# A change to a kernel

A Trainium2 kernel in raw Bass. Each change is traced through the code before it is run; then its result is given, and at the end why.

## The inputs

From the reference program:

~~~python
kernel_name = 'mk_adj_ffn_d2_adj_r2_2b304d'
~~~

The reference program's inputs, by name, type and shape:

~~~text
x: float32 [8192, 128]
adj: int32 [8192, 8192]
L0_gnn_W: float32 [128, 128]
L0_gnn_a: float32 [256, 1]
L0_ffn_W_gat: float32 [128, 16]
L0_ffn_att_src: float32 [4, 4]
L0_ffn_att_dst: float32 [4, 4]
L0_ffn_b_gat: float32 [16]
L0_ffn_ln_gamma: float32 [16]
L0_ffn_ln_beta: float32 [16]
L0_ffn_W1: float32 [4, 128, 256]
L0_ffn_b1: float32 [4, 256]
L0_ffn_W2: float32 [4, 256, 128]
L0_ffn_b2: float32 [4, 128]
L0_ffn_edge_index: int32 [2, 524288]
L1_gnn_W1: float32 [128, 128]
L1_gnn_b1: float32 [128]
L1_gnn_W2: float32 [128, 128]
L1_gnn_Ww: float32 [1, 128]
L1_gnn_bw: float32 [1]
L1_ffn_router_w: float32 [8, 128]
L1_ffn_w1: float32 [8, 341, 128]
L1_ffn_w2: float32 [8, 128, 341]
L1_ffn_w3: float32 [8, 341, 128]
~~~

## The kernel

This version passes the check below. Parts that the changes do not touch are left out, as marked.

~~~python
import math
from contextlib import ExitStack
import concourse.bass as bass
from concourse import mybir
ALU = mybir.AluOpType
ACT = mybir.ActivationFunctionType
AX = mybir.AxisListType
F32 = mybir.dt.float32
BF16 = mybir.dt.bfloat16
I32 = mybir.dt.int32
U16 = mybir.dt.uint16
U8 = mybir.dt.uint8
FP8 = mybir.dt.float8e4
P = 128
BANK = 512
# ... lines 16 to 20 left out
FLAT = 5000.0
BYTE_ONE = 2.0 ** -9
EARLY = 3
# ... lines 24 to 29 stand in the diff
    def __call__(self, ins):
        self.n += 1
        ins.then_inc(self.sem, 1)
        self.eng.wait_ge(self.sem, self.n)
class Phase:
# ... lines 35 to 44 left out
    def sbuf(self, name, shape, dtype=F32):
        return self.stack.enter_context(self.nc.sbuf_tensor(f"{self.tag}_{name}", shape, dtype))
    def psum(self, name, shape, dtype=F32):
        return self.stack.enter_context(self.nc.psum_tensor(f"{self.tag}_{name}", shape, dtype))
    def sem(self, name):
        sem = self.nc.alloc_semaphore(f"{self.tag}_{name}")
        self.taken.append(sem.num)
        return sem
    def sems(self, *names):
        return [self.sem(n) for n in names]
def norm_whole(nc, dve, step, X, Y, work, small, rsqrt_ready, sqrt_done, width):
    T = X.shape[1]
# ... lines 57 to 67 left out
def make_identity(nc, ident):
    with Phase(nc, "id") as ph:
        zeroed, made = ph.sems("zeroed", "made")
        with nc.Block() as block:
            @block.gpsimd
            def _(pool):
                nc.gpsimd.memset(ident[:], 0.0).then_inc(zeroed, 1)
                pool.wait_ge(zeroed, 1)
                nc.gpsimd.affine_select(out=ident[:], in_=ident[:], compare_op=ALU.not_equal, fill=1.0, base=0,
                                        pattern=[[-1, P]], channel_multiplier=1).then_inc(made, 1)
                pool.wait_ge(made, 1)
def project_edges(nc, ident, x, X, W_gat, att_src, att_dst, XT, tab, tab_out, rows):
    N, D = x.shape
    T = N // P
    G = T // 4
    Q = 4
    QT = T // Q
    HE = W_gat.shape[1]
    NH, NE = att_src.shape
    with Phase(nc, "pj1") as ph:
# ... lines 88 to 95 left out
        w_in, exp_ok, var_ok, sqrt_ok, rstd_ok, dve_step, y_ok = ph.sems("w_in", "exp_ok", "var_ok", "sqrt_ok", "rstd_ok", "dve_step", "y_ok")
        xt_ok, xt_out, h_ok, tab_ok = ph.sems("xt_ok", "xt_out", "h_ok", "tab_ok")
        x_in = [ph.sem(f"x_in{q}") for q in range(Q)]
        mean, var, rstd, shift = (small[:, k, :] for k in range(4))
        def quarter(q):
            return slice(q * QT, (q + 1) * QT)
        with nc.Block() as block:
# ... lines 103 to 152 left out
            def _(act):
                for q in range(Q):
                    nc.scalar.activation(E[:, quarter(q), :], X[:, quarter(q), :], ACT.Exp).then_inc(exp_ok, 1)
                for q in range(Q):
# ... lines 157 to 163 left out
                    for g in range(q * QT // 4, (q + 1) * QT // 4):
                        act.wait_ge(xt_ok, g + 1)
                        nc.scalar.copy(XT[:, 4 * g:4 * g + 4, :], PS[:, g % 4, :].rearrange("p (t d) -> p t d", t=4)).then_inc(xt_out, 1)
            @block.tensor
            def _(pe):
# ... lines 169 to 184 left out
                for g in range(G - 4, G):
                    ins = project(g)
# ... lines 187 to 198 stand in the diff
    LOGC = (rec.shape[0] // P).bit_length() - 1
    LOGF = NF.bit_length() - 1
# ... lines 201 to 203 left out
    T, D = H.shape[1], H.shape[2]
    G = T // 4
    assert T * D == 2 * CE and CE >= 4 * 4 * D
    with Phase(nc, "sort") as ph:
        partB = ph.sbuf("partB", [P, CE], BF16)
        recs = ph.sbuf("recs", [P, CE + 2 * GC, 3], I32)
        value = ph.sbuf("value", [P, P, GC], BF16)
        tri = ph.sbuf("tri", [P, P])
        ones = ph.sbuf("ones", [P, P])
        both = ph.sbuf("both", [P, 2, CE], BF16)
        partC, offC = both[:, 0, :], both[:, 1, :]
        with Phase(nc, "pack") as pk:
# ... lines 216 to 220 left out
            V = pk.sbuf("V", [P, CE])
# ... lines 222 to 229 left out
            src_in, dst_in, made, z_ok, step_p, dve_step, cnt_ok, tot_ok = pk.sems(
# ... lines 231 to 234 left out
            spare = recs[:].rearrange("p c k -> p (c k)").bitcast(F32)
            stay, word, place_no = [spare[:, k * CE:(k + 1) * CE] for k in range(3)]
            XR = partB[:].bitcast(F32)[:, 0:16 * D].rearrange("p (b t d) -> p b t d", b=4, t=4)
            HX = offB[:].bitcast(F32)[:, 0:16 * D].rearrange("p (b t d) -> p b t d", b=4, t=4)
            HG, XT = [HX[:, k] for k in range(2)], [HX[:, 2 + k] for k in range(2)]
# ... lines 240 to 250 left out
            rstd, shift = [word[:, k * T:(k + 1) * T] for k in range(2)]
# ... lines 252 to 266 left out
            BEFORE, AMID, AFTER = 13, 18, 40
# ... lines 268 to 271 left out
            ext = pk.sbuf("ext", [P, 2])
# ... lines 273 to 276 left out
            SC = pk.psum("sc", [P, BANK])
# ... lines 278 to 285 left out
            HC = CE // 2
# ... lines 287 to 290 left out
            with nc.Block() as block:
# ... lines 292 to 339 left out
                def _(dve):
# ... lines 341 to 441 left out
                    nc.vector.tensor_scalar(diag[:], ident[0:2, 0:2], ext2[:], None, ALU.mult).then_inc(diag_ok, 1)
                    step(nc.vector.memset(recs[:, CE:CE + 2 * GC, :], 0))
                    for k in range(2):
                        dve.wait_ge(h_out[k], 16 * (G // 2))
# ... lines 446 to 455 left out
                    def groups_of(k, most, width, least=1.0):
                        step(nc.vector.tensor_scalar(scr[0:1, k:k + 1], most, least, float(width - 1), ALU.max, ALU.add))
                        step(nc.vector.tensor_copy(scri[0:1, 0:1], scr[0:1, k:k + 1]))
                        step(nc.vector.tensor_scalar(ctl[0:1, k:k + 1], scri[0:1, 0:1], width.bit_length() - 1, None, ALU.arith_shift_right))
                    step(nc.vector.tensor_reduce(scr[0:1, 4:5], PS[0:1, P:2 * P], AX.X, ALU.max))
                    step(nc.vector.tensor_reduce(scr[0:1, 5:6], PS[0:1, 2 * P:3 * P], AX.X, ALU.max))
# ... lines 462 to 467 stand in the diff
                    def load(u):
                        act.dma_start(XR[:, u % 4], xv[u % G]).then_inc(x_in[u % 4], 16)
                    def empty(some):
# ... lines 471 to 494 left out
                    act.wait_ge(measured, G)
# ... lines 496 to 591 left out
        with Phase(nc, "bucket") as pb:
            OFC = [pb.sbuf(f"OFC{k}", [P, NF, GC], BF16) for k in range(2)]
            OPC = [pb.sbuf(f"OPC{k}", [P, P, GC], BF16) for k in range(2)]
# ... lines 595 to 600 left out
            some = pb.sbuf("some", [P, NF])
            held = pb.sbuf("held", [P, NF])
            most = pb.sbuf("most", [P, 2])
# ... lines 604 to 615 left out
            eaten, emptied = pb.sems("eaten", "emptied")
            raw_in = [pb.sem(f"raw_in{k}") for k in range(NRB)]
            pk_out = [pb.sem(f"pk_out{k}") for k in range(2)]
            HC = CE // 2
            HISTC = pb.psum("histc", [P, BANK])
# ... lines 621 to 627 stand in the diff
                @block.gpsimd
                def _(pool):
                    nc.gpsimd.iota(tile_no[:], pattern=[[1, NF], [0, GB]], base=0, channel_multiplier=0,
                                   allow_small_or_imprecise_dtypes=True).then_inc(made, 1)
                    nc.gpsimd.memset(empty[:, :, 0], P).then_inc(empty_ok, 1)
                    nc.gpsimd.memset(empty[:, :, 1], 0).then_inc(empty_ok, 1)
                    nc.gpsimd.memset(keep[:], 1.0).then_inc(pool_step, 1)
                    pool.wait_ge(pool_step, 1)
# ... lines 636 to 643 left out
                def _(act):
                    rows = adjacency_rows(adj)
                    def load(s):
                        u, t = divmod(s, RT)
                        act.dma_start(RAW[s % NRB][:], rows[1 + u // MORE, EARLY + u % MORE, t]).then_inc(raw_in[s % NRB], 16)
# ... lines 649 to 657 left out
                            act.wait_ge(pk_out[j % 2], 16 * (j // 2))
                        nc.scalar.copy(PKD[j % 2][:, c * KB * WORDS:(c + 1) * KB * WORDS], BP[:, u % 2, 0:KB * WORDS]).then_inc(emptied, 1)
# ... lines 660 to 665 stand in the diff
                    sp.wait_ge(rounds_ok, 1)
                    fills = sp.value_load(ctl[0:1, 4:5], min_val=1, max_val=(1 << LOGC) // (FILL * NF))
                    with sp.Fori(0, fills) as i:
                        sp.dma_start(slots[:, bass.ds(i * (FILL * NF), FILL * NF), :], empty[:]).then_inc(fill_out, 16)
                    groups = sp.value_load(ctl[0:1, 2:3], min_val=1, max_val=CE // GB)
                    with sp.Fori(0, groups) as i:
                        sp.wait_ge(placed, i + 1)
                        sp.sem_inc(passed, 1)
                        sp.dma_start(plan[:, bass.ds(i * GB, GB), :], recs[:, bass.ds(i * GB, GB), :]).then_inc(plan_out, 16)
                    filled = sp.snap(fills * 16)
                    stored = sp.snap(groups * 16 + 16)
                    sp.wait_ge(fill_out, filled)
                    sp.sem_inc(passed, 1)
# ... lines 679 to 687 stand in the diff
                    step.now(nc.vector.memset(held[:], 0.0))
                    dve.wait_ge(made, 2)
# ... lines 690 to 698 left out
                    first = dve.snap(groups * COUNT + 1)
# ... lines 700 to 711 left out
                    with dve.Fori(0, groups) as i:
                        step = LoopSteps(dve, dve_step, first + 8 + i * EDGE)
                        cols = bass.ds(i * GB, GB)
# ... lines 715 to 728 left out
                        step.now(nc.vector.tensor_tensor(recs[:, cols, 2], ri[:, 2, :], ri[:, 3, :], ALU.bitwise_or))
                        dve.sem_inc(placed, 1)
                        assert step.n == EDGE
# ... lines 732 to 738 stand in the diff
                    dve.wait_ge(held_ok, 2)
                    dve.wait_ge(rows_in, 16)
                    nc.vector.memset(H[:, :, D - 1], 1.0).then_inc(held_ok, 1)
# ... lines 742 to 748 stand in the diff
                        for u in some:
                            if u >= 2:
# ... lines 751 to 764 left out
                    with pe.Fori(0, same_groups) as i:
                        for b in range(2):
                            pe.wait_ge(same_hot, 2 * i + b + 1)
# ... lines 768 to 770 left out
                    nc.tensor.matmul(HISTC[:, 0:NF], zero[:], zero[:, 0:NF], start=False, stop=True, skip_group_check=True).then_inc(same_ok, 1)
def scatter_records(nc, pool, ph, rec, plan, ctl):
    HC = 8
# ... lines 774 to 777 left out
    ahead_in, copied, passed = ph.sem("ahead_in"), ph.sem("part_copied"), ph.sem("scat_passed")
# ... lines 779 to 781 left out
    def group(i):
        pool.wait_ge(ahead_in, i * 16 + 16)
        pool.sem_inc(passed, 1)
        for h in range(2):
# ... lines 786 to 791 left out
            if h:
                pool.dma_start(ahead[:], plan[:, bass.ds((i + 1) * GROUP, GROUP), :]).then_inc(ahead_in, 16)
# ... lines 794 to 806 left out
def one_hots_across(nc, off_hot, part_hot, value, off, part, NF, GC):
    return (nc.vector.tensor_tensor(off_hot[:], value[:, 0:NF, :], off.unsqueeze(1).to_broadcast([P, NF, GC]), ALU.is_equal),
            nc.vector.tensor_tensor(part_hot[:], value[:], part.unsqueeze(1).to_broadcast([P, P, GC]), ALU.is_equal))
def top_two(nc, step, score, left, sel, best, free):
    NE = score.shape[2]
    T = score.shape[1]
    src = score
    for k in range(2):
# ... lines 815 to 817 left out
        for e in range(NE):
            step(nc.vector.tensor_tensor(sel[k][:, :, e], sel[k][:, :, e], free, ALU.mult))
            if e < NE - 1:
                step(nc.vector.tensor_tensor(free, free, sel[k][:, :, e], ALU.subtract))
# ... lines 822 to 828 stand in the diff
    NH = HE // NE
    T = N // P
    VW = NH + HE
    CK = 16
    RG = T // CK
    MOST = rec.shape[0] // (P * T)
    rv = rec.rearrange("(p c) k -> p c k", p=P)
    D, HID = W1.shape[1], W1.shape[2]
    K = HID // P
    NG = N // BANK
# ... lines 839 to 848 stand in the diff
        levels = ph.sbuf("levels", [1, 1], I32)
        offs = ph.sbuf("offs", [1, 1], I32)
        shift = ph.sbuf("shift", [P, 1])
# ... lines 852 to 856 left out
        rc_in = [ph.sem(f"rc_in{k}") for k in range(RG)]
        with Phase(nc, "pre") as pp:
# ... lines 859 to 864 left out
            dve_step, ext_ok, turned, diag_ok, all_ok = pp.sems("dve_step", "ext_ok", "turned", "diag_ok", "all_ok")
            with nc.Block() as block:
                @block.sync
                def _(sp):
                    sp.dma_start(RC[0][:], rv[:, 0:CK, :]).then_inc(rc_in[0], 16)
# ... lines 870 to 898 left out
                def _(pe):
                    pe.wait_ge(ext_ok, 1)
                    nc.tensor.transpose(PS[0:2 * NH, 0, 0:P], ext[:], ident[:]).then_inc(turned, 1)
                    pe.wait_ge(diag_ok, 1)
                    nc.tensor.matmul(PS[:, 1, 0:2 * NH], one8[:], diag[:], start=True, stop=True).then_inc(all_ok, 1)
        with Phase(nc, "edges") as pr:
            GT = [pr.sbuf(f"GT{k}", [P, CK, TW]) for k in range(RG)]
# ... lines 906 to 909 left out
            VP = pr.sbuf("VP", [P, CK, 3, VW], BF16)
            df = pr.sbuf("df", [P, CK])
            adv = pr.sbuf("adv", [P, CK, NH])
            lim = pr.sbuf("lim", [P, CK, NH])
            most = pr.sbuf("most", [P, CK, NH])
            lg = pr.sbuf("lg", [P, CK, NH])
            z = pr.sbuf("z", [P, CK, NH])
            val = pr.sbuf("val", [P, CK, VW])
            rem = pr.sbuf("rem", [P, CK, VW])
# ... lines 919 to 921 left out
            ny = pr.sbuf("ny", [P, 2, T, NH])
            den = pr.sbuf("den", [P, T, NH])
            good = pr.sbuf("good", [P, T, NH])
# ... lines 925 to 930 stand in the diff
            b2part = pr.sbuf("b2part", [P, NE, D], BF16)
            b2s = pr.sbuf("b2s", [P, NE, GQ, D], BF16)
            oneB = pr.sbuf("oneB", [P, P], BF16)
            HH = [[YB[0][:, b * K + k, :] for k in range(K)] for b in range(2)]
            YS = [YB[1][:, e, :] for e in range(NE)]
            HP = pr.psum("hp", [P, K, BANK])
            YP = pr.psum("yp", [P, BANK])
# ... lines 938 to 943 stand in the diff
                "dve_step", "node_ok", "node_exp", "passed", "counted", "last_in", "id_ok")
            w_in, b2_clear, b2_in, b2_ok, h_ok, hid_ok, y_ok, y_used = pr.sems(
# ... lines 946 to 952 stand in the diff
            def levels_of(eng):
                return eng.value_load(levels[0:1, 0:1], min_val=1, max_val=MOST_LEVELS)
# ... lines 955 to 958 left out
            with nc.Block() as block:
                @block.sync
                def _(sp):
                    def load(first, g, k):
                        sp.wait_ge(gt_read, k + 1)
                        sp.sem_inc(passed, 1)
                        sp.dma_start(RC[g][:], rv[:, first, :]).then_inc(rc_in[g], 16)
                    sp.wait_ge(b2_clear, 1)
                    for r in range(NB2):
                        sp.dma_start(b2f[32 * r:32 * r + 1, :, :], b2.rearrange("(o e) d -> o e d", o=1)).then_inc(b2_in, 16)
                    sp.dma_start(up[:], W1.rearrange("e c h -> c e h")).then_inc(w_in, 16)
                    for k in range(K):
                        sp.dma_start(down[:, :, k, :], W2[:, k * P:(k + 1) * P, :].rearrange("e h c -> h e c")).then_inc(w_in, 16)
# ... lines 972 to 977 stand in the diff
                        sp.dma_start(par[:, k, :], v.rearrange("(o c) -> o c", o=1).to_broadcast([P, HE])).then_inc(last_in, 16)
                    before = sp.value_load(ctl[0:1, 5:6], min_val=LEAD, max_val=MOST - 1)
                    n = levels_of(sp)
                    with sp.Fori(0, n) as l:
                        off = begin(sp, l)
# ... lines 983 to 985 left out
                        end = off + before
# ... lines 987 to 989 left out
                    total = begin(sp, n)
                    sp.wait_ge(rc_in[0], total * 16 + 16)
                    sp.sem_inc(passed, 1)
                @block.gpsimd
# ... lines 994 to 999 stand in the diff
                    with pool.Fori(0, n) as l:
                        off = begin(pool, l)
                        with pool.Fori(0, rounds) as r:
                            for g in range(RG):
                                pool.wait_ge(gt_read, (off + r) * RG + g + 1)
                                pool.sem_inc(passed, 1)
                                pool.wait_ge(rc_in[g], (off + r) * 16 + 16)
                                pool.sem_inc(passed, 1)
                                for c in range(CK):
                                    if c and c % PACE == 0:
                                        pool.wait_ge(gt_in[g], (off + r) * (16 * CK) + 16 * c)
                                        pool.sem_inc(passed, 1)
                                    pool.indirect_dma_start(GT[g][:, c, :], None, tab,
                                                            bass.IndirectOffsetOnAxis(ap=RC[g][:, c, 1:2], axis=0)).then_inc(gt_in[g], 16)
                @block.vector
                def _(dve):
                    rounds = rounds_of(dve)
                    step = LoopSteps(dve, dve_step)
                    now = step.now
                    nc.vector.memset(b2f, 0.0).then_inc(b2_clear, 1)
                    nc.vector.tensor_copy(identB[:], ident[:]).then_inc(id_ok, 1)
# ... lines 1021 to 1026 stand in the diff
                        now(nc.vector.tensor_copy(df[:], RC[g][:, :, 0]))
                        now(nc.vector.tensor_tensor(OH[g][:], node_no[:].unsqueeze(1).to_broadcast([P, CK, P]),
                                                    df[:].unsqueeze(2).to_broadcast([P, CK, P]), ALU.is_equal))
                        dve.sem_inc(oh_ok, 1)
                    def gather_sums(g, seen):
                        dve.wait_ge(sc_ok, seen)
                        dve.sem_inc(passed, 1)
                        for h in range(2):
                            o = g * CK + h * HK
                            now(nc.vector.tensor_reduce(red[h][:], OUT[h][:, 0:HK * 3 * VW].rearrange("p (c k v) -> p c v k", c=HK, k=3), AX.X, ALU.add))
                            now(nc.vector.tensor_tensor(acc[:, o:o + HK, :], acc[:, o:o + HK, :], red[h][:], ALU.add))
                        dve.sem_inc(acc_ok, 1)
                    dve.wait_ge(counted, 1)
                    dve.wait_ge(rc_in[0], 16)
# ... lines 1041 to 1052 left out
                    def heads(x):
                        return x.rearrange("p c (h e) -> p c h e", h=NH)
                    def over(x):
# ... lines 1056 to 1065 stand in the diff
                        now(nc.vector.tensor_tensor(nz[:, :, 1, :], a_dst, among(lastrow[:, HE:HE + NH], T), ALU.add))
                        now(nc.vector.tensor_tensor(ny[:, 0], a_dst, among(ext[:, 0:NH], T), ALU.add))
# ... lines 1068 to 1071 left out
                        now(nc.vector.tensor_scalar(nz[:], nz[:], LEVEL, None, ALU.min))
                        dve.sem_inc(node_ok, 1)
# ... lines 1074 to 1122 stand in the diff
                        now(nc.vector.tensor_tensor(todo[:], todo[:], good[:], ALU.subtract))
                        now(nc.vector.tensor_scalar(den[:], den[:], 1e-16, None, ALU.add))
# ... lines 1125 to 1136 left out
                def _(act):
                    rounds = rounds_of(act)
                    for e in range(NE):
                        act.sem_inc(y_out[e], 16)
                    act.sem_inc(hid_ok, K)
                    act.sem_inc(y_used, 1)
                    act.sem_inc(oht_ok, 2)
                    def turned_hots(k):
                        act.wait_ge(lk_ok, k + 1)
# ... lines 1146 to 1170 left out
                    with act.Fori(0, n) as l:
                        off = begin(act, l)
# ... lines 1173 to 1197 left out
                def _(pe):
# ... lines 1199 to 1215 left out
                    def look_up(k, g):
# ... lines 1217 to 1224 left out
                        pe.wait_ge(lk_read, k + 1)
# ... lines 1226 to 1231 left out
                        ins.then_inc(lk_ok, 1)
                    def scatter(k, g):
                        pe.wait_ge(vp_ok, k + 1)
# ... lines 1235 to 1237 left out
                        for c in range(CK):
                            o = c % HK * 3 * VW
# ... lines 1240 to 1245 stand in the diff
                    pe.wait_ge(b2_ok, 1)
                    pe.wait_ge(w_in, 16 * (1 + K + NE * K))
                    n = levels_of(pe)
                    with pe.Fori(0, n) as l:
                        off = begin(pe, l)
                        with pe.Fori(0, LEAD) as r:
                            for g in range(RG):
                                k, q = (off + r) * RG + g, r * RG + g
                                u = (l * NG + q) * NE
                                slab = [q]
                                hidden(u, 0)
# ... lines 1257 to 1266 stand in the diff
                                look_up(k, g)
                                scatter(k, g)
        with Phase(nc, "nodes") as pc:
# ... lines 1270 to 1277 left out
            dve_step, var_ok, sqrt_ok, top_ok, top_exp = pc.sems("dve_step", "var_ok", "sqrt_ok", "top_ok", "top_exp")
            with nc.Block() as block:
                @block.sync
                def _(sp):
                    for j in range(len(YB)):
                        sp.dma_start(YB[j][:], y[1 + j * NE:1 + (j + 1) * NE].rearrange("e p c -> p e c")).then_inc(y_in[j], 16)
# ... lines 1284 to 1310 left out
class LoopSteps:
    def __init__(self, eng, sem, base=0):
        self.eng, self.sem, self.base, self.n = eng, sem, base, 0
    def __call__(self, ins):
        self.n += 1
        ins.then_inc(self.sem, 1)
        return self.base + self.n
    def now(self, ins):
        self.eng.wait_ge(self.sem, self(ins))
def attend_leaky(nc, adj, adjT, H, WD, srow, scol, dcol, low, levels, prop, ident, packed_adj, weights, beside):
    D = prop.shape[2]
    T = prop.shape[1] - 4
    N = T * P
# ... lines 1324 to 1333 left out
    PAIRS = 4
    V = T // 2
    JP = T // PAIRS
    VP = V // PAIRS
# ... lines 1338 to 1345 left out
    with Phase(nc, "at0") as ph:
# ... lines 1347 to 1369 left out
        start_ok, sum_ok, sum_out, mean_ok, mean_out, dve_step, passed = ph.sems(
            "start_ok", "sum_ok", "sum_out", "mean_ok", "mean_out", "dve_step", "passed")
        turned, relud, made, mult, agg_out, projected, res_out, ev_ok, exp_ok, q_ok, q_out = ph.sems(
            "turned", "relud", "made", "mult", "agg_out", "projected", "res_out", "ev_ok", "exp_ok", "q_ok", "q_out")
# ... lines 1374 to 1381 left out
        START, AT_LEVEL, IN_BODY = 2, 8, 9
# ... lines 1383 to 1618 left out
def attend_route(nc, ident, adjT, X, F, row_w, dcol, low, levels, router_w, slots, tiles):
    T, D = F.shape[1], F.shape[2]
    N = T * P
    D1 = D + 1
    QT = adjT.shape[3] // P
    JB = 8
    C = T // JB
    NQ = T // QT
    HQ = T // 4
    NBUF = 4
    GB = 2
    NE = router_w.shape[0]
# ... lines 1631 to 1634 left out
    with Phase(nc, "at1") as ph:
# ... lines 1636 to 1653 left out
        first = ph.sbuf("first", [P, QT, NE])
        again = ph.sbuf("again", [P, NE, QT])
        region = ph.sbuf("region", [P, NE])
        base = ph.sbuf("base", [P, NE])
# ... lines 1658 to 1663 left out
        both = ph.sbuf("both", [P, NE, QT])
        count = ph.sbuf("count", [P, NE, QT])
# ... lines 1666 to 1677 left out
        used, fin, dve_step, ev_ok, exp_ok, left_ok, part_ok, split_ok, passed = ph.sems(
            "used", "fin", "dve_step", "ev_ok", "exp_ok", "left_ok", "part_ok", "split_ok", "passed")
# ... lines 1680 to 1682 left out
        dest_ok, sent, all_sent, rw_in, r_ok, r_out, made, pool_step, count_ok, zeroed = ph.sems(
            "dest_ok", "sent", "all_sent", "rw_in", "r_ok", "r_out", "made", "pool_step", "count_ok", "zeroed")
# ... lines 1685 to 1687 left out
        START = 2
        ROUTE = 40
        AT_LEVEL, IN_BODY = 4 + 4 * 4, GB * (QT * 9 + ROUTE)
# ... lines 1691 to 1888 left out
                def over(x, n):
                    return x.unsqueeze(2).to_broadcast([P, QT, n])
# ... lines 1891 to 1990 left out
def experts(nc, tag, X, XT, G, hidden, up, down, gate=None, b1=None, b2=None, gates=None, out=None):
    T, D = X.shape[1], X.shape[2]
    GT = BANK // P
    NG = T // GT
    NE = G.shape[2]
    parts = hidden_parts(hidden)
    K = len(parts)
# ... lines 1998 to 2105 left out
def experts_routed(nc, ident, X, F, hidden, weights, slots, tiles, y, out):
    T, D = X.shape[1], X.shape[2]
    N = T * P
    GT = BANK // P
    B = 3
    NI = (tiles.shape[2] - B) // B
    QT = 16
    NQ = T // QT
    parts = hidden_parts(hidden)
    K = len(parts)
    MOST = slots.shape[0] - BANK
    NE, WW = weights.shape[0], weights.shape[2]
# ... lines 2118 to 2132 left out
        turned, xs_ok, h_ok, silu_ok, hid_ok, y_ok, ys_ok, meta_ok, passed, x_out = ph.sems(
            "turned", "xs_ok", "h_ok", "silu_ok", "hid_ok", "y_ok", "ys_ok", "meta_ok", "passed", "x_out")
# ... lines 2135 to 2288 left out
def combine_project(nc, ident, X, F, G, y, YB, y_in, w1, w2, w3, wts, row_w, dcol, low, levels, W1, b1, W2, Ww, bw):
    T, D = X.shape[1], X.shape[2]
    NE = G.shape[2]
# ... lines 2292 to 2297 left out
    HID = W1.shape[0]
    Q = 4
    QG, QT, QE = NG // Q, T // Q, NE1 // Q
    NT = 3
    assert NG == 2 * NY and NE1 == 8 and GQ == 4
    with Phase(nc, "cmb") as ph:
# ... lines 2304 to 2315 left out
        ext = ph.sbuf("ext", [P, 3])
# ... lines 2317 to 2322 left out
        SC = ph.psum("sc", [P, BANK])
# ... lines 2324 to 2327 left out
        p_in, rep_ok, c_ok, c_out, var_ok, sqrt_ok, rstd_ok, dve_step, f_ok, t_ok, t_out, d_ok = ph.sems(
            "p_in", "rep_ok", "c_ok", "c_out", "var_ok", "sqrt_ok", "rstd_ok", "dve_step", "f_ok", "t_ok", "t_out", "d_ok")
        ext_ok, ext_turned, diag_ok, all_ok, u_ok = ph.sems("ext_ok", "ext_turned", "diag_ok", "all_ok", "u_ok")
        mean, var, rstd, shift = (small[:, k, :] for k in range(4))
        def quarter(q):
            return slice(q * QT, (q + 1) * QT)
        with nc.Block() as block:
# ... lines 2335 to 2441 left out
            def _(dve):
# ... lines 2443 to 2493 left out
                both = SC[:, 0:2 * T].rearrange("p (t k) -> p t k", k=2)
# ... lines 2495 to 2504 left out
                nc.vector.tensor_scalar(diag[:], ident[0:3, 0:3], ext3[:], None, ALU.mult).then_inc(diag_ok, 1)
# ... lines 2506 to 2514 left out
def graph_network(nc, x, adj, L0_gnn_W, L0_gnn_a, L0_ffn_W_gat, L0_ffn_att_src, L0_ffn_att_dst, L0_ffn_b_gat,
# ... lines 2516 to 2518 left out
    N, D = x.shape
    T = N // P
    NE0, NE1 = L0_ffn_W1.shape[0], L1_ffn_w1.shape[0]
    HID1 = L1_ffn_w1.shape[1]
    NH, HE = L0_ffn_att_src.shape[0], L0_ffn_b_gat.shape[0]
    E = L0_ffn_edge_index.shape[1]
    def dram(name, shape, dtype=F32):
        return nc.dram_tensor(name, shape, dtype).ap()
    adjT = dram("adjT", (T // 4, P, T, 4 * P), U8)
# ... lines 2528 to 2533 stand in the diff
    srow = dram("srow", (N + 4 * P, 1))
    SLOT_TILES = 2 * N // BANK + NE1 - 1
# ... lines 2536 to 2538 left out
    with Phase(nc, "top") as top:
        ident = top.sbuf("ident", [P, P])
        ctl = top.sbuf("ctl", [1, 8], I32)
        repeat = top.sbuf("repeat", [P, T])
# ... lines 2543 to 2545 left out
        scol = top.sbuf("scol", [P, T])
        dcol = top.sbuf("dcol", [P, T])
# ... lines 2548 to 2554 stand in the diff
        attend_leaky(nc, adj, adjT, H, WD, srow, scol, dcol, low, levels, wide, ident, packed_adj, weights,
                     beside=lambda pool, at: scatter_records(nc, pool, at, rec, plan, ctl))
        F = H
# ... lines 2558 to 2561 left out
        with Phase(nc, "f0") as ph:
            XT = F
            rows = ph.sbuf("rows", [P, T, HE + 2 * NH])
            G = ph.sbuf("G", [P, T, NE0])
            tab_out = ph.sem("tab_out")
# ... lines 2567 to 2573 stand in the diff
        tiles = top.sbuf("tiles", [1, 2, SLOT_TILES + 3], I32)
        attend_route(nc, ident, adjT, X, F, row_w, dcol1, low1, levels1, L1_ffn_router_w, slots, tiles)
        experts_routed(nc, ident, X, F, HID1, wts, slots, tiles, y1, out)
# ... lines 2577 to 2583 left out
    for name, value in inputs.items():
# ... lines 2585 to 2591 left out
~~~

## The check

Each version is built for the chip and then run in the instruction-level simulator with its race detector on. The run must end, and the outputs must be finite and agree with the reference within bounds. A version can fail by a data race, a semaphore race, a deadlock, NaN or inf, wrong values, a read of memory that it has not written, or a refusal by the build. The simulator fills memory that was never written with NaN and refuses most reads of bytes that still belong to an earlier tile.

## Change 1, to the kernel above

~~~diff
--- before.py
+++ after.py
@@ -24,6 +24,10 @@
 TAKEN = 5
 WORDS = 32
 LEVEL = 60.0
+COUNTED = 4
+SETS = 17
+GC = 8
+HELD = SETS * COUNTED * GC
 class Chain:
     def __init__(self, eng, sem):
         self.eng, self.sem, self.n = eng, sem, 0
@@ -187,12 +191,11 @@
                 ins.then_inc(h_ok, 1)
 def adjacency_rows(adj):
     return adj.rearrange("(q t p) (c w) -> q c t p w", t=4, p=P, w=CW)
-def sort_and_project(nc, ident, edge_index, N, rec, plan, ctl, repeat,
+def sort_and_project(nc, ident, edge_index, N, rec, plan, ctl, repeat, classes,
                      x, W, a, H, stored_rows, WD, srow, scol, dcol, low, levels, adj, packed_adj, weights):
     E = edge_index.shape[1]
     CE = E // P
     NF = N // P
-    GC = 8
     GB = 64
     TRASH = 2 * N
     LOGP = P.bit_length() - 1
@@ -462,6 +465,7 @@
                     groups_of(0, scr[0:1, 4:5], 2 * GC, 2 * GC + 1.0)
                     groups_of(2, scr[0:1, 4:5], GB)
                     groups_of(3, scr[0:1, 5:6], GC)
+                    step(nc.vector.tensor_scalar(ctl[0:1, 3:4], ctl[0:1, 3:4], float(HELD // GC), 1.0, ALU.subtract, ALU.max))
                 @block.scalar
                 def _(act):
                     xv = x.rearrange("(g t p) d -> g p t d", p=P, t=4)
@@ -621,7 +625,8 @@
             BASE = pb.psum("base", [P, 2, BANK])
             same_hot, same_counted, same_ok, zero_ok, made, cleared, empty_ok, dve_step, held_ok, base_ok, rounds_ok, placed = pb.sems(
                 "same_hot", "same_counted", "same_ok", "zero_ok", "made", "cleared", "empty_ok", "dve_step", "held_ok", "base_ok", "rounds_ok", "placed")
-            fill_out, plan_out, pool_step, rows_in, passed = pb.sems("fill_out", "plan_out", "pool_step", "rows_in", "passed")
+            fill_out, plan_out, pool_step, rows_in, passed, classes_out = pb.sems(
+                "fill_out", "plan_out", "pool_step", "rows_in", "passed", "classes_out")
             COUNT, EDGE = 3, 13
             slots = rec.rearrange("(p c) k -> p c k", p=P)
             with nc.Block() as block:
@@ -660,6 +665,8 @@
                 @block.sync
                 def _(sp):
                     sp.dma_start(H[:], stored_rows).then_inc(rows_in, 16)
+                    for k in range(2):
+                        sp.dma_start(classes[:, k], both[:, k, :].rearrange("p (b c) -> p b c", b=2)[:, :, 0:HELD]).then_inc(classes_out, 16)
                     sp.wait_ge(cleared, 1)
                     sp.dma_start(plan[:, CE:CE + 2 * GC, :], recs[:, CE:CE + 2 * GC, :]).then_inc(plan_out, 16)
                     sp.wait_ge(empty_ok, 2)
@@ -679,9 +686,10 @@
                     sp.wait_ge(plan_out, stored)
                     sp.sem_inc(passed, 1)
                     sp.wait_ge(rows_in, 16)
+                    sp.wait_ge(classes_out, 32)
                 @block.vector
                 def _(dve):
-                    same_groups = dve.value_load(ctl[0:1, 3:4], min_val=1, max_val=HC // GC)
+                    same_groups = dve.value_load(ctl[0:1, 3:4], min_val=1, max_val=(HC - HELD) // GC)
                     groups = dve.value_load(ctl[0:1, 2:3], min_val=1, max_val=CE // GB)
                     nc.vector.memset(zero[:], 0.0).then_inc(zero_ok, 1)
                     step = LoopSteps(dve, dve_step)
@@ -732,7 +740,7 @@
                     with dve.Fori(0, same_groups) as i:
                         for b in range(2):
                             dve.wait_ge(same_counted, 2 * i + b + 1)
-                            cols = bass.ds(i * GC + b * HC, GC)
+                            cols = bass.ds(i * GC + b * HC + HELD, GC)
                             one_hots_across(nc, OFC[b], OPC[b], value, offC[:, cols], partC[:, cols], NF, GC)[1].then_inc(same_hot, 1)
                     dve.wait_ge(same_ok, 1)
                     nc.vector.tensor_copy(repeat[:], HISTC[:, 0:NF]).then_inc(held_ok, 1)
@@ -742,7 +750,7 @@
                     dve.wait_ge(held_ok, 3)
                 @block.tensor
                 def _(pe):
-                    same_groups = pe.value_load(ctl[0:1, 3:4], min_val=1, max_val=HC // GC)
+                    same_groups = pe.value_load(ctl[0:1, 3:4], min_val=1, max_val=(HC - HELD) // GC)
                     pe.wait_ge(zero_ok, 1)
                     nc.tensor.matmul(HISTC[:, 0:NF], zero[:], zero[:, 0:NF], start=True, stop=False, skip_group_check=True).then_inc(same_counted, 2)
                     def pack(some):
@@ -822,7 +830,7 @@
         if k == 0:
             step(nc.vector.scalar_tensor_tensor(out=left, in0=sel[0], scalar=-LOW, in1=score, op0=ALU.mult, op1=ALU.add))
             src = left
-def edge_gates(nc, ident, rec, tab, tab_out, rows, ctl, repeat, b_gat, ln_gamma, ln_beta, G, XT, W1, b1, W2, b2, y, YB, y_in):
+def edge_gates(nc, ident, rec, tab, tab_out, rows, ctl, repeat, classes, b_gat, ln_gamma, ln_beta, G, XT, W1, b1, W2, b2, y, YB, y_in):
     N, TW = tab.shape
     NE = G.shape[2]
     HE = b_gat.shape[0]
@@ -839,10 +847,12 @@
     GQ = BANK // P
     NB2 = 3
     LEAD = NG // RG
+    PAIRS = 2 * COUNTED
+    SOON = 3
     HK = CK // 2
     PACE = 4
     a_src, a_dst = rows[:, :, HE:HE + NH], rows[:, :, HE + NH:TW]
-    assert HID == K * P and K == 2 and NE == 4 and RG == 4 and LEAD == 4
+    assert HID == K * P and K == 2 and NE == 4 and RG == 4 and LEAD == 4 and SETS == LEAD * RG + 1
     with Phase(nc, "gat") as ph:
         near = ph.sbuf("near", [P, T, 3 * NH], BF16)
         ext = ph.sbuf("ext", [P, 2 * NH])
@@ -925,6 +935,12 @@
             A = YB[2][:].rearrange("p e (c w) -> p (e c w)", c=4).rearrange("p (k t e) -> p k t e", k=2, t=T)
             b2f = YB[3][:, 0, :].rearrange("p (e d) -> p e d", e=NE)
             b2lo = YB[3][:, 1:3, :].rearrange("p k (e d) -> p k e d", e=NE)
+            total = pr.sbuf("total", [P, T])
+            spare = [YB[k][:].rearrange("p e c -> p (e c)").bitcast(BF16) for k in range(4, 8)]
+            kept = spare[0][:, 0:4 * HELD].rearrange("p (k b c) -> p k b c", k=2, b=2)
+            value = spare[0][:, 4 * HELD:4 * HELD + P * GC].rearrange("p (v c) -> p v c", c=GC)
+            OPC = [spare[1 + n // 4][:, n % 4 * P * GC:(n % 4 + 1) * P * GC].rearrange("p (v c) -> p v c", c=GC) for n in range(PAIRS)]
+            OFC = [spare[3][:, n * T * GC:(n + 1) * T * GC].rearrange("p (v c) -> p v c", c=GC) for n in range(PAIRS)]
             up = pr.sbuf("up", [P, NE, HID])
             down = pr.sbuf("down", [P, NE, K, D])
             b1col = pr.sbuf("b1col", [P, NE, K])
@@ -938,6 +954,9 @@
             TB = [pr.psum(f"tb{h}", [P, HK * P], BF16) for h in range(2)]
             LK = pr.psum("lk", [P, BANK])
             OUT = [pr.psum(f"out{h}", [P, BANK]) for h in range(2)]
+            HIST = LK[:, BANK - T:BANK]
+            classes_in, value_ok, same_hot, same_ok, same_read = pr.sems(
+                "classes_in", "value_ok", "same_hot", "same_ok", "same_read")
             level_ok, oh_ok, turned, oht_ok, lk_ok, lk_read, z_ok, w_ok, gt_read, vp_ok, sc_ok, acc_ok = pr.sems(
                 "level_ok", "oh_ok", "turned", "oht_ok", "lk_ok", "lk_read", "z_ok", "w_ok", "gt_read", "vp_ok", "sc_ok", "acc_ok")
             dve_step, node_ok, node_exp, passed, counted, last_in, id_ok = pr.sems(
@@ -946,7 +965,8 @@
                 "w_in", "b2_clear", "b2_in", "b2_ok", "h_ok", "hid_ok", "y_ok", "y_used")
             y_out = [pr.sem(f"y_out{e}") for e in range(NE)]
             gt_in = [pr.sem(f"gt_in{k}") for k in range(RG)]
-            START, IN_CHUNK, AHEAD, AT_END = 11, 20, 13, 12
+            START, IN_CHUNK, AHEAD, AMID, AT_END = 11, 20, 10, 5, 12
+            IN_LEAD, IN_LEVEL = IN_CHUNK + 1, AHEAD + LEAD * RG + AMID + AT_END
             far = 1 << 21
             def rounds_of(eng):
                 return eng.value_load(ctl[0:1, 1:2], min_val=LEAD + 1, max_val=MOST)
@@ -972,6 +992,7 @@
                     for e in range(NE):
                         for k in range(K):
                             sp.dma_start(b1col[:, e, k:k + 1], b1[e, k * P:(k + 1) * P].rearrange("(h o) -> h o", o=1)).then_inc(w_in, 16)
+                    sp.dma_start(kept, classes).then_inc(classes_in, 16)
                     sp.wait_ge(tab_out, 16)
                     sp.dma_start(lastrow[:], tab[N - 1:N, :].to_broadcast([P, TW])).then_inc(last_in, 16)
                     for k, v in enumerate((b_gat, ln_gamma, ln_beta)):
@@ -994,6 +1015,8 @@
                 def _(pool):
                     nc.gpsimd.iota(node_no[:], pattern=[[1, P]], base=0, channel_multiplier=0,
                                    allow_small_or_imprecise_dtypes=True).then_inc(counted, 1)
+                    nc.gpsimd.iota(value, pattern=[[1, P], [0, GC]], base=0, channel_multiplier=0,
+                                   allow_small_or_imprecise_dtypes=True).then_inc(value_ok, 1)
                     pool.wait_ge(tab_out, 16)
                     rounds = rounds_of(pool)
                     n = levels_of(pool)
@@ -1021,6 +1044,7 @@
                     now(nc.vector.memset(acc[:], 0.0))
                     dve.sem_inc(gt_read, RG)
                     dve.sem_inc(lk_read, 1)
+                    dve.sem_inc(same_read, 1)
                     dve.sem_inc(acc_ok, 1)
                     dve.sem_inc(level_ok, 1)
                     def one_hots(g):
@@ -1056,10 +1080,59 @@
                         return x.unsqueeze(3).to_broadcast([P, x.shape[1], NH, NE])
                     def among(x, n):
                         return x.unsqueeze(1).to_broadcast([P, n, x.shape[1]])
+                    def count_hots(some, j):
+                        for n in some:
+                            cols = bass.ds(j * (COUNTED * GC) + n // 2 * GC, GC)
+                            ins = one_hots_across(nc, OFC[n], OPC[n], value, kept[:, 1, n % 2, cols], kept[:, 0, n % 2, cols], T, GC)[1]
+                        if PAIRS - 1 in some:
+                            ins.then_inc(same_hot, 1)
+                    def add_counts(j):
+                        dve.wait_ge(same_ok, j + 1)
+                        dve.sem_inc(passed, 1)
+                        now(nc.vector.tensor_tensor(total[:], total[:], HIST, ALU.add))
+                        dve.sem_inc(same_read, 1)
+                    def chunk(r, g, l, counting):
+                        k = (off + r) * RG + g
+                        dve.wait_ge(lk_ok, k + 2)
+                        dve.sem_inc(passed, 1)
+                        now(nc.vector.tensor_reduce(adv[:], LK[:, 0:CK * 3 * NH].rearrange("p (c k h) -> p c h k", c=CK, k=3), AX.X, ALU.add))
+                        dve.sem_inc(lk_read, 1)
+                        now(nc.vector.tensor_tensor(lim[:], adv[:], among(ext[:, 0:NH], CK), ALU.add))
+                        now(nc.vector.scalar_tensor_tensor(out=most[:], in0=lim[:], scalar=0.2, in1=lim[:], op0=ALU.mult, op1=ALU.max))
+                        now(nc.vector.tensor_scalar(most[:], most[:], shift[:], None, ALU.subtract))
+                        dve.wait_ge(gt_in[g], (off + r) * (16 * CK) + 16 * CK)
+                        dve.sem_inc(passed, 1)
+                        now(nc.vector.tensor_tensor(lg[:], GT[g][:, :, HE:HE + NH], adv[:], ALU.add))
+                        now(nc.vector.scalar_tensor_tensor(out=z[:], in0=lg[:], scalar=0.2, in1=lg[:], op0=ALU.mult, op1=ALU.max))
+                        now(nc.vector.tensor_tensor(z[:], z[:], most[:], ALU.subtract))
+                        now(nc.vector.tensor_scalar(z[:], z[:], LEVEL, None, ALU.min))
+                        dve.sem_inc(z_ok, 1)
+                        dve.wait_ge(rc_in[(g + 1) % RG], (off + r) * 16 + (16 if g + 1 < RG else 32))
+                        dve.sem_inc(passed, 1)
+                        one_hots((g + 1) % RG)
+                        dve.wait_ge(w_ok, k + 1)
+                        dve.sem_inc(passed, 1)
+                        now(nc.vector.tensor_tensor(heads(val[:, :, NH:VW]), heads(GT[g][:, :, 0:HE]), over(val[:, :, 0:NH]), ALU.mult))
+                        dve.sem_inc(gt_read, 1)
+                        now(nc.vector.tensor_copy(VP[:, :, 0, :], val[:]))
+                        now(nc.vector.tensor_tensor(rem[:], val[:], VP[:, :, 0, :], ALU.subtract))
+                        now(nc.vector.tensor_copy(VP[:, :, 1, :], rem[:]))
+                        now(nc.vector.tensor_tensor(rem[:], rem[:], VP[:, :, 1, :], ALU.subtract))
+                        now(nc.vector.tensor_copy(VP[:, :, 2, :], rem[:]))
+                        dve.sem_inc(vp_ok, 1)
+                        if counting:
+                            add_counts(l * SETS + r * RG + g)
+                            count_hots(range(SOON), r * RG + g + 1)
+                        gather_sums(g, k + 1)
+                        if counting:
+                            count_hots(range(SOON, PAIRS), r * RG + g + 1)
+                    dve.wait_ge(classes_in, 16)
+                    dve.wait_ge(value_ok, 1)
                     n = levels_of(dve)
                     with dve.Fori(0, n) as l:
                         off = begin(dve, l)
-                        step = LoopSteps(dve, dve_step, START + off * (RG * IN_CHUNK) + l * (AHEAD + AT_END))
+                        first = START + off * (RG * IN_CHUNK) + l * IN_LEVEL
+                        step = LoopSteps(dve, dve_step, first)
                         now = step.now
                         dve.wait_ge(last_in, 64)
                         now(nc.vector.tensor_tensor(nz[:, :, 0, :], a_src, a_dst, ALU.add))
@@ -1074,49 +1147,34 @@
                         dve.wait_ge(node_exp, l + 1)
                         dve.sem_inc(passed, 1)
                         own, twin = nz[:, :, 0, :], nz[:, :, 1, :]
-                        now(nc.vector.tensor_tensor(twin, twin, repeat[:].unsqueeze(2).to_broadcast([P, T, NH]), ALU.mult))
+                        now(nc.vector.tensor_copy(total[:], repeat[:]))
+                        now(nc.vector.tensor_tensor(heads(A[:, 0]), heads(rows[:, :, 0:HE]), over(own), ALU.mult))
+                        count_hots(range(PAIRS), 0)
+                        assert step.n == AHEAD, step.n
+                        dve.sem_inc(passed, 1)
+                        with dve.Fori(0, LEAD) as r:
+                            step = LoopSteps(dve, dve_step, first + AHEAD + r * (RG * IN_LEAD))
+                            now = step.now
+                            for g in range(RG):
+                                chunk(r, g, l, True)
+                            assert step.n == RG * IN_LEAD, step.n
+                        step = LoopSteps(dve, dve_step, first + AHEAD + LEAD * RG * IN_LEAD)
+                        now = step.now
+                        add_counts(l * SETS + SETS - 1)
+                        now(nc.vector.tensor_tensor(twin, twin, total[:].unsqueeze(2).to_broadcast([P, T, NH]), ALU.mult))
                         now(nc.vector.tensor_tensor(den[:], own, twin, ALU.add))
-                        now(nc.vector.tensor_tensor(heads(A[:, 0]), heads(rows[:, :, 0:HE]), over(own), ALU.mult))
                         now(nc.vector.tensor_tensor(heads(A[:, 1]), over(twin), heads(among(lastrow[:, 0:HE], T)), ALU.mult))
                         now(nc.vector.tensor_tensor(A[:, 0], A[:, 0], A[:, 1], ALU.add))
-                        assert step.n == AHEAD, step.n
+                        assert step.n == AMID, step.n
                         dve.sem_inc(passed, 1)
-                        with dve.Fori(0, rounds) as r:
-                            step = LoopSteps(dve, dve_step, START + AHEAD + (off + r) * (RG * IN_CHUNK) + l * (AHEAD + AT_END))
+                        with dve.Fori(LEAD, rounds) as r:
+                            step = LoopSteps(dve, dve_step, first + AHEAD + LEAD * RG + AMID + r * (RG * IN_CHUNK))
                             now = step.now
                             for g in range(RG):
-                                k = (off + r) * RG + g
-                                dve.wait_ge(lk_ok, k + 2)
-                                dve.sem_inc(passed, 1)
-                                now(nc.vector.tensor_reduce(adv[:], LK[:, 0:CK * 3 * NH].rearrange("p (c k h) -> p c h k", c=CK, k=3), AX.X, ALU.add))
-                                dve.sem_inc(lk_read, 1)
-                                now(nc.vector.tensor_tensor(lim[:], adv[:], among(ext[:, 0:NH], CK), ALU.add))
-                                now(nc.vector.scalar_tensor_tensor(out=most[:], in0=lim[:], scalar=0.2, in1=lim[:], op0=ALU.mult, op1=ALU.max))
-                                now(nc.vector.tensor_scalar(most[:], most[:], shift[:], None, ALU.subtract))
-                                dve.wait_ge(gt_in[g], (off + r) * (16 * CK) + 16 * CK)
-                                dve.sem_inc(passed, 1)
-                                now(nc.vector.tensor_tensor(lg[:], GT[g][:, :, HE:HE + NH], adv[:], ALU.add))
-                                now(nc.vector.scalar_tensor_tensor(out=z[:], in0=lg[:], scalar=0.2, in1=lg[:], op0=ALU.mult, op1=ALU.max))
-                                now(nc.vector.tensor_tensor(z[:], z[:], most[:], ALU.subtract))
-                                now(nc.vector.tensor_scalar(z[:], z[:], LEVEL, None, ALU.min))
-                                dve.sem_inc(z_ok, 1)
-                                dve.wait_ge(rc_in[(g + 1) % RG], (off + r) * 16 + (16 if g + 1 < RG else 32))
-                                dve.sem_inc(passed, 1)
-                                one_hots((g + 1) % RG)
-                                dve.wait_ge(w_ok, k + 1)
-                                dve.sem_inc(passed, 1)
-                                now(nc.vector.tensor_tensor(heads(val[:, :, NH:VW]), heads(GT[g][:, :, 0:HE]), over(val[:, :, 0:NH]), ALU.mult))
-                                dve.sem_inc(gt_read, 1)
-                                now(nc.vector.tensor_copy(VP[:, :, 0, :], val[:]))
-                                now(nc.vector.tensor_tensor(rem[:], val[:], VP[:, :, 0, :], ALU.subtract))
-                                now(nc.vector.tensor_copy(VP[:, :, 1, :], rem[:]))
-                                now(nc.vector.tensor_tensor(rem[:], rem[:], VP[:, :, 1, :], ALU.subtract))
-                                now(nc.vector.tensor_copy(VP[:, :, 2, :], rem[:]))
-                                dve.sem_inc(vp_ok, 1)
-                                gather_sums(g, k + 1)
+                                chunk(r, g, l, False)
                             assert step.n == RG * IN_CHUNK, step.n
                         end = off + rounds
-                        step = LoopSteps(dve, dve_step, START + AHEAD + end * (RG * IN_CHUNK) + l * (AHEAD + AT_END))
+                        step = LoopSteps(dve, dve_step, START + AHEAD + LEAD * RG + AMID + end * (RG * IN_CHUNK) + l * IN_LEVEL)
                         now = step.now
                         now(nc.vector.tensor_tensor(den[:], den[:], acc[:, :, 0:NH], ALU.add))
                         now(nc.vector.scalar_tensor_tensor(out=good[:], in0=den[:], scalar=0.5, in1=todo[:], op0=ALU.is_gt, op1=ALU.mult))
@@ -1240,6 +1298,16 @@
                             ins = nc.tensor.matmul(OUT[c // HK][:, o:o + 3 * VW], OH[g][:, c, :], VP[:, c, :, :].rearrange("p k v -> p (k v)"),
                                                    start=True, stop=True)
                         ins.then_inc(sc_ok, 1)
+                    def count(j):
+                        pe.wait_ge(same_hot, j + 1)
+                        pe.sem_inc(passed, 1)
+                        pe.wait_ge(same_read, j + 1)
+                        pe.sem_inc(passed, 1)
+                        for n in range(PAIRS):
+                            for c in range(GC):
+                                ins = nc.tensor.matmul(HIST, OPC[n][:, :, c], OFC[n][:, :, c], start=(n == 0 and c == 0),
+                                                       stop=(n == PAIRS - 1 and c == GC - 1), skip_group_check=True)
+                        ins.then_inc(same_ok, 1)
                     rounds = rounds_of(pe)
                     pe.sem_inc(lk_ok, 1)
                     pe.wait_ge(id_ok, 1)
@@ -1257,10 +1325,13 @@
                                 look_up(k, g)
                                 for e in range(1, NE):
                                     hidden(u + e, e)
+                                    if e == 2:
+                                        count(l * SETS + q)
                                     output(u + e - 1, e - 1)
                                     if e == 3:
                                         scatter(k, g)
                                 output(u + NE - 1, NE - 1)
+                        count(l * SETS + SETS - 1)
                         with pe.Fori(LEAD, rounds) as r:
                             for g in range(RG):
                                 k = (off + r) * RG + g
@@ -2528,6 +2599,7 @@
     packed_adj = dram("packed_adj", (T // 4, P, T * WORDS), U16)
     rec = dram("rec", (E * T, 2), I32)
     plan = dram("plan", (P, L0_ffn_edge_index.shape[1] // P + 16, 3), I32)
+    classes = dram("classes", (P, 2, 2, HELD), BF16)
     tab = dram("tab", (N, HE + 2 * NH))
     rows0 = dram("rows0", (P, T, D))
     y0 = dram("y0", (1 + T // 4 * NE0, P, BANK))
@@ -2548,7 +2620,7 @@
         low = top.sbuf("low", [P, 1])
         levels = top.sbuf("levels", [1, 1], I32)
         weights = top.sbuf("weights", [P, WORDS // 4], BF16)
-        sort_and_project(nc, ident, L0_ffn_edge_index, N, rec, plan, ctl, repeat,
+        sort_and_project(nc, ident, L0_ffn_edge_index, N, rec, plan, ctl, repeat, classes,
                          x, L0_gnn_W, L0_gnn_a, H, rows0, WD, srow, scol, dcol, low, levels, adj, packed_adj, weights)
         wide = top.sbuf("X", [P, T + 4, D])
         X = wide[:, 4:, :]
@@ -2567,7 +2639,7 @@
             project_edges(nc, ident, x, X, L0_ffn_W_gat, L0_ffn_att_src, L0_ffn_att_dst, XT, tab, tab_out, rows)
             YB = [ph.sbuf(f"YB{j}", [P, NE0, BANK]) for j in range(8)]
             y_in = [ph.sem(f"y_in{j}") for j in range(8)]
-            edge_gates(nc, ident, rec, tab, tab_out, rows, ctl, repeat, L0_ffn_b_gat, L0_ffn_ln_gamma, L0_ffn_ln_beta, G, XT,
+            edge_gates(nc, ident, rec, tab, tab_out, rows, ctl, repeat, classes, L0_ffn_b_gat, L0_ffn_ln_gamma, L0_ffn_ln_beta, G, XT,
                        L0_ffn_W1, L0_ffn_b1, L0_ffn_W2, L0_ffn_b2, y0, YB, y_in)
             combine_project(nc, ident, X, F, G, y0, YB, y_in, L1_ffn_w1, L1_ffn_w2, L1_ffn_w3, wts, row_w, dcol1, low1, levels1,
                             L1_gnn_W1, L1_gnn_b1, L1_gnn_W2, L1_gnn_Ww, L1_gnn_bw)
~~~

### Trace

1. Hunks, in order.
   - Constants: `HELD = SETS*COUNTED*GC` = 17·4·8 = 544.
   - `sort_and_project` gains `classes`. `ctl[3]` is reduced by 68, floor 1.
   - Semaphore `classes_out` and two DMAs from `both` to DRAM `classes`. The "same" loops start at column HELD.
   - `edge_gates`: `total`, and views on YB[4..7]: `kept`, `value`, `OPC`, `OFC`. `HIST` is the last T columns of PSUM `LK`. Five new semaphores. AHEAD is 10, AMID 5, IN_LEAD 21.
   - The sync queue loads `kept`; the gpsimd block fills `value`.
   - The Vector block is split into lead rounds with `add_counts`/`count_hots` and rounds without. PE gets `count`.
   - Top level: DRAM `classes` and the arguments.

2. Do shapes fit? LEAD·RG = NG = 16 gives N = 8192, T = 64. YB[j] holds 4·512 fp32, so 4096 bf16 per partition. `kept` takes 2176 and `value` 1024, ending at 3200. Eight OPC tiles of 1024 fill spare[1] and spare[2]; eight OFC tiles of 512 fill spare[3] exactly. The printed aliases use YB[0] to YB[3] only. The last `cols` has j = 16: 16·32 + 3·8 + 8 = 544 = HELD. All fit.

3. Is `classes` written before it is read? Two DMAs of 16 each, then `sp.wait_ge(classes_out, 32)` at the end of the bucket block; `kept` is loaded in a later phase, and Vector has `dve.wait_ge(classes_in, 16)`. `both` holds k = 0 as part and k = 1 as offset, and `kept[:, 1, ...]` goes in as `off`, `kept[:, 0, ...]` as `part`. Correct order. The filling of `both` past the records is in left-out lines, so that cannot be judged here.

4. Remainder in the bucket: 68 groups per half are taken out of `ctl[3]`, and the loop starts at `+ HELD`. CE = 32·D by the assert `T * D == 2 * CE`; the constant bound `(HC - HELD) // GC` ends exactly at each half's end. Where few groups exist, one extra group past HELD is read, which again rests on the unseen filler. No overlap: sets 0..16 cover columns 0..543.

5. Step counts. Before the split point: the old 13 less five moved operations is 8, plus `total` copy and A[:,0] gives 10 = AHEAD. AMID: `add_counts` 1, twin, den, A1, add = 5. A chunk: 4 + 4 + 2 + 1 + 5 + 4 = 20, plus one for counting = 21. After the lead: first + 10 + 4·84 + 5 = first + 351; the loop base at r = 4 is first + 10 + 16 + 5 + 320 = first + 351. One level is 10 + 336 + 5 + 80(rounds−4) + 12 = 80·rounds + 43, and IN_LEVEL = 10+16+5+12 = 43. The bases agree.

6. Can it deadlock? Level 0: `count_hots(range(8), 0)` makes same_hot 1; same_read starts at 1; `count(0)` passes and makes same_ok 1. Vector chunk 0 awaits same_ok 1 after `vp_ok`; PE issues `count(q)` at e = 2, before `scatter` at e = 3. Chunk 0 ends with same_hot 2, and PE's `count(1)` follows. Chunk 15 gives same_hot 17, `count(16)` runs, `add_counts(16)` makes same_read 18. Level 1 starts at j = 17, needing 18 of each. The chain advances.

7. Hot tiles: may Vector overwrite OPC while PE reads? Chunk q writes set q+1 only after `add_counts`, which waits `same_ok, j + 1`, raised by the last matmul of set q. Closed by that wait. The increment on the eighth pair's last compare covers the earlier compares, since the VectorE queue is strict FIFO.

8. PSUM bits: `count` issues 64 matmuls without another PE instruction between, only the first with `start=True`. A clear by it changes bits over the LK bank, not the look-up's data. Sums come out right as far as bits go.

9. Bank use: `HIST = LK[:, BANK - T:BANK]` lies in the same 2 KiB bank and on the same 128 partitions as the look-up columns. Is every Vector read of that bank ordered against PE's writes? Per q, PE runs `look_up(k, g)`, raising lk_ok to k+2, then two `hidden` calls and one `output`, then `count(l*SETS + q)`. Vector's chunk q waits `lk_ok, k + 2` and does `tensor_reduce(adv[:], LK[:, 0:CK * 3 * NH]...)`, then raises lk_read.
   `count(q)` waits only for same_hot q+1 and same_read q+1. Take q = 1: same_hot 2 is raised by the last compare of chunk 0, and same_read 2 by chunk 0's `add_counts`. Both precede chunk 1's reduce. `lk_read` is awaited only in the next `look_up`. So PE's `count(1)` and Vector's reduce of LK in chunk 1 have no order. If PE sits at `wait_ge(same_hot, 2)`, that compare releases both at nearly the same moment: 64 matmuls into the LK bank and the reduce out of it. The printed lines of `hidden` and `output` callers show no wait on lk_read.

10. The reverse direction: `add_counts(q)` reads HIST after `vp_ok` is raised. PE then runs `scatter(k)`, `output`, and the next `look_up`, whose `wait_ge(lk_read, k + 1)` was met by the early reduce, not by same_read. So `look_up(k+1)` may write the LK bank while Vector reads HIST. The sharpest case is after the lead: `count(16)` raises same_ok, Vector starts `add_counts(16)`, and PE's following instructions are round LEAD's `look_up`. Any waits in its left-out lines 1217 to 1224 are unseen; no printed one names same_read.

11. Weight of this: the bytes are disjoint, yet the Trainium skill's PSUM page states that a TensorE write and a VectorE access on one bank and quadrant at the same time is a collision, disjoint columns included, and says to guard by bank rather than by address. Passing places such as `BP[:, u % 2, ...]` give concurrent traffic separate banks; here hp 2, yp 1, tb 2, lk 1, out 2 already fill eight, which leaves HIST no bank of its own.

12. Other operands: `value` is filled by gpsimd in SBUF, awaited by `value_ok`; values to 127 are exact in bf16. `total` is copied from `repeat` before `add_counts`. The int32 subtract-and-max is small and exact.

13. Forecast: counters, shapes and values hold. The first fault met would be the unordered sharing of the LK bank, in `count` against the `adv` reduce and in `look_up` against `add_counts`. The remaining doubt is whether actual or checked overlap is judged by bank rather than by byte; the check names bank conflicts, so a data race is expected.

Verdict before the run: it fails with a data race (chance of passing: 36 in 100).

### Result

The version failed with a data race.

~~~text
PsumBankConflict: PSUM bank conflict (core 0): PE WRITE(edges_lk) and the earlier DVE READ(edges_lk) both use PSUM bank 5, partitions 0-31, and nothing orders them: the earlier instruction is DVE instruction #1772 and engine PE is only synchronized with DVE instructions through #1771.
Prior Instruction I-8436 : DVE TensorReduce out=[dt.float32@edges_adv_set:[[64, 128], [1, 64]]] in=[dt.float32@edges_lk_set:[[512, 128], [12, 16], [1, 4], [4, 3]]] op=AluOpType.add axis=AxisListType.X  update:S[edges_dve_step]++1
Current Instruction I-10780 :  PE Matmult out=[dt.float32@edges_lk_set+448:[[512, 128], [1, 64]]] in=[dt.bfloat16@f0_YB7_set:[[4096, 128], [8, 64]], dt.bfloat16@f0_YB5_set:[[4096, 128], [8, 128]]] start_tensor_calc=True stop_tensor_calc=False tile_size=(128, 128) tile_position=(0, 0) 
~~~

## Trying a fix

Step 9 found it: PE I-10780, the first matmul of `count` into `edges_lk+448`, meets DVE I-8436, the `adv` reduce #1772, in bank 5, with PE synchronized through #1771. `count` needs `lk_read`; step 10's reverse needs `same_read` before each `look_up`, after the lead too.

~~~diff
--- before.py
+++ after.py
@@ -1323,8 +1323,12 @@
                                 slab = [q]
                                 hidden(u, 0)
+                                pe.wait_ge(same_read, l * SETS + q + 1)
+                                pe.sem_inc(passed, 1)
                                 look_up(k, g)
                                 for e in range(1, NE):
                                     hidden(u + e, e)
                                     if e == 2:
+                                        pe.wait_ge(lk_read, k + 2)
+                                        pe.sem_inc(passed, 1)
                                         count(l * SETS + q)
                                     output(u + e - 1, e - 1)
@@ -1333,4 +1337,6 @@
                                 output(u + NE - 1, NE - 1)
                         count(l * SETS + SETS - 1)
+                        pe.wait_ge(same_read, l * SETS + SETS + 1)
+                        pe.sem_inc(passed, 1)
                         with pe.Fori(LEAD, rounds) as r:
                             for g in range(RG):
~~~

`look_up(k)` precedes the new `lk_read` wait, so chunk k's reduce can reach k + 2. The `same_read` waits need only `add_counts` calls whose `count` is already issued, so no printed cycle appears. Both directions on bank 5 are then ordered. The last `count` follows chunk 15 through `same_hot`. The risk is a left-out dependency in the Scalar block, register pressure from the new wait values, or a later fault hidden by this one. Chance of passing: 77 in 100.

The patched version passed the check.

The run confirms that the waits satisfy the check without deadlock; the version was not run on a chip. They cure the fault by real ordering of PE and Vector on the shared bank. The overlap of `count` with the `adv` reduce, and of `look_up` with `add_counts`, is given up; counting stays in the lead rounds. The `lk_read` wait could also stand inside `count`, whose own `same_read` wait now repeats the earlier one in the calls inside the lead loop. No run tested the three added waits separately.

## Why change 1 failed

The deciding rule, in the message and in the Trainium skill's page on PSUM, is per bank and quadrant, disjoint columns included. Before the change, `look_up` was the only PE function that the printed lines tie to LK, and `pe.wait_ge(lk_read, k + 1)` guarded it. The new `count` wrote that bank with no such wait. Where the two accesses overlap on a chip, the run can end with status 1004 and the read mostly returns wrong data.

The trace in hindsight. The forecast of a data race was right, and step 9 decided it. Its example q = 1 holds; q = 0 is equally open, through `count_hots(range(PAIRS), 0)`.

Step 13 is false in one clause: the check as printed names a data race and does not name bank conflicts; only the message shows that the bank decides.

Step 10 named a second fault, `look_up` against `add_counts`. No run shows it alone, but the patched version closes it with its `same_read` waits. Step 4 rested on the left-out filler, step 8 on the left-out body of `look_up`, step 10 partly on the same lines, and step 11 on a `BP` whose declaration is not printed.

To carry over. When a change puts a second result into free columns of a PSUM bank already in use, check that any two accesses by different engines to that bank in the same 32-partition quadrant are ordered, whichever comes first, reads and writes alike; disjoint columns give no protection.
